# A change to a kernel

A Trainium2 kernel in raw Bass for eight cores. Each change is traced through the code before it is run; then its result is given, and at the end why.

## The inputs

From the reference program:

~~~python
kernel_name = 'mk_conv_preact_d4_conv_nchw128_921e75'
~~~

The reference program's inputs, by name, type and shape, before any split over the cores:

~~~text
x: float32 [4, 128, 128, 128]
L0_conv_ln_w: float32 [128]
L0_conv_ln_b: float32 [128]
L0_conv_W_in: float32 [512, 128]
L0_conv_conv_w: float32 [256, 4]
L0_conv_conv_b: float32 [256]
L0_conv_W_xproj: float32 [40, 256]
L0_conv_W_dt: float32 [256, 8]
L0_conv_b_dt: float32 [256]
L0_conv_A_log: float32 [256, 16]
L0_conv_D: float32 [256]
L0_conv_W_out: float32 [128, 256]
L1_conv_w_kg: float32 [36, 32, 3, 3]
L1_conv_b_kg: float32 [36]
L1_conv_w_pw: float32 [128, 32, 1, 1]
L1_conv_b_pw: float32 [128]
L2_conv_weight: float32 [8, 128, 128, 3, 3]
L2_conv_bias_e: float32 [8, 128]
L2_conv_fc_w: float32 [8, 128]
L2_conv_fc_b: float32 [8]
L2_conv_se_w1: float32 [16, 128]
L2_conv_se_w2: float32 [128, 16]
L3_conv_weight: float32 [128, 128, 3, 3]
L3_conv_conv_bias: float32 [128]
L3_conv_bias: float32 [1]
~~~

## The kernel

This version passes the check below. Parts that the changes do not touch are left out, as marked.

~~~python
from contextlib import ExitStack
import numpy as np
import concourse.bass as bass
from concourse import mybir
from concourse.bass import ds
F32 = mybir.dt.float32
F32R = mybir.dt.float32r
ALU = mybir.AluOpType
ACT = mybir.ActivationFunctionType
CORES = 8
BATCH, C, H, W = 4, 128, 128, 128
ROWS = 4
T = ROWS * W
TILES = H // ROWS
SPLIT = CORES // BATCH
OWN = TILES // SPLIT
HALVES = 2
DS = 16
D_CONV = 4
QUADS = 4
STATES = 4
GROUPS = DS // STATES
UNITS = HALVES * GROUPS
NUNITS = UNITS * TILES
X_BUFS, DA_BANKS, ZS_BUFS, U_BUFS = 5, 3, 3, 2
# ... lines 26 to 33 stand in the diff
KERNELS = 4 * TAPS
MODES = 16
RING, SPECTRUM_RING = 2, 4
BC_BANKS = 4
WINS1, W2_AT, W3_AT, CONV_AT = 3, 6, 6, 5
DFT_LAG, KEEP_LAG, NORM_LEAD = 2, 3, 2
WINDOW_AT = OWN + 4, OWN + 5
BY_COLUMNS_AT, LOW_AT, JOIN_AT, REST_AT = (4, 5, 6), 0, (1, 3), 6
PADW = W + 2
LN_EXP = "natural_log_exp_and_others"
SILU = "silu_and_others"
# ... lines 45 to 51 stand in the diff
def steps():
    return range(FIRST, LAST + 1)
def tile_at(w, stage):
    t, left = divmod(w - AT[stage], UNITS)
    return t if left == 0 and 0 <= t < TILES else None
# ... lines 57 to 66 stand in the diff
    return POOLED[n]
def vectored(n):
    return VECTORED[n]
def c_spread(g, n):
    return sum(on_pool(UNITS * t + g) or on_pool(UNITS * t + GROUPS + g) for t in range(n))
def held(q):
    return q % UNITS == UNITS - 1
def due(q):
    return q + 2 if on_pool(q) or held(q) else q + 1
def shape_tables():
    f = np.float64
    eye = np.eye(C, dtype=f)
    mean = np.full((C, C), 1.0 / C)
    group = np.kron(np.eye(C // 4), np.full((4, 4), 0.25))
    state_sel = np.zeros((C, DS))
    for n in range(DS):
        state_sel[C_ROW + STATES * (n % STATES) + n // STATES, n] = 1.0
    sum_sel = np.kron(np.eye(C // QUADS), np.ones((STATES, 1)))
    kernel_sel = np.zeros((C, KERNELS))
    for m in range(KERNELS):
        kernel_sel[m, m] = kernel_sel[64 + m, m] = 1.0
    shift_sel = np.zeros((C, 3, C))
    for kx in range(3):
        for m in range(KERNELS):
            shift_sel[KERNELS * kx + m, kx, m] = shift_sel[KERNELS * kx + m, kx, 64 + m] = 1.0
    two_pi = 2 * np.pi / W
    w, fr, hh = np.arange(W), np.arange(MODES), np.arange(H)
    fw = np.zeros((W, MODES, 2))
    fw[:, :, 0], fw[:, :, 1] = np.cos(two_pi * np.outer(w, fr)), -np.sin(two_pi * np.outer(w, fr))
    cos_h, sin_h = np.cos(two_pi * np.outer(hh, fr)), np.sin(two_pi * np.outer(hh, fr))
    fh = np.stack([np.stack([cos_h, -sin_h], 1), np.stack([sin_h, cos_h], 1)], 1)
    rot = np.zeros((2, 2, MODES, 2, MODES))
    for axis, phase in ((0, fr[None, :] + 0 * fr[:, None]), (1, fr[:, None] + 0 * fr[None, :])):
        for r in range(2):
            rot[axis, 0, :, r, :] = np.cos(two_pi * phase)
            rot[axis, 1, :, r, :] = (1, -1)[r] * np.sin(two_pi * phase)
    ta = np.zeros((4, 2, MODES, TILES, ROWS, 4, 2))
    for fy in range(4):
        c, s = (np.transpose(v.reshape(TILES, ROWS, MODES), (2, 0, 1)) for v in (cos_h, sin_h))
        ta[fy, 0, :, :, :, fy, 0], ta[fy, 1, :, :, :, fy, 0] = c, -s
        ta[fy, 0, :, :, :, fy, 1], ta[fy, 1, :, :, :, fy, 1] = s, c
    tb = np.zeros((4, ROWS, 4, 2, ROWS, W))
# ... lines 109 to 117 left out
        "t_shift_sel": shift_sel,
        "t_fw": fw.reshape(W, 32), "t_fh": fh.reshape(H, 64), "t_rot": rot.reshape(1, -1),
        "t_ta": ta.reshape(C, TILES * 32), "t_tb": np.stack([tb[:, :, 0], -tb[:, :, 1]], 1).reshape(C, T),
    }
def build(nc, io, out):
    ctx = ExitStack()
    with ctx:
        def sb(name, shape, dt=F32):
            return ctx.enter_context(nc.sbuf_tensor(name, shape, dt))
        def sem(name):
            return ctx.enter_context(nc.semaphore(name))
        xres = sb("xres", [C, (H + 2) * W])
        square = sb("square", [C, 4 * C])
        ident, center, meanmat, groupmat = (square[:, C * k:C * (k + 1)] for k in range(4))
        c_sel = sb("c_sel", [C, GROUPS, C])
        sum_sel = sb("sum_sel", [C, C // QUADS])
        hl = [sb(f"hl{p}", [C, T], F32R) for p in range(2)]
        w_c = sb("w_c", [C, D_CONV, HALVES * C])
        w_z = sb("w_z", [C, HALVES * C])
        w_x = sb("w_x", [C, HALVES, C])
        w_dt = sb("w_dt", [C, HALVES, C])
        w_out = sb("w_out", [C, HALVES, C])
        w_skip = sb("w_skip", [C, HALVES, C])
        a_neg = sb("a_neg", [C, UNITS * QUADS])
        state = sb("state", [C, UNITS * QUADS])
        cols = sb("cols", [C, 64])
        (ln_w, ln_b, eps_gn, b_kg, b_pw, b_e, b_l3, b_one) = (cols[:, k:k + 1] for k in range(8))
        x_bias, z_bias, conv_b, row_on, d_skip = (cols[:, 8 + 2 * k:10 + 2 * k] for k in range(5))
        dt_one, cen_bias = row_on[:, 0:1], row_on[:, 1:2]
        gmean, grstd, dmean, gvar, se, avg, se_mid, se_exp, glog, spare, gshift = (
            cols[:, 18 + k:19 + k] for k in range(11))
        mv = cols[:, 30:32]
        neg_mean, neg_dmean, totals = cols[:, 56:57], cols[:, 57:58], cols[:, 58:60]
        conv_w = cols[:, 32:40].rearrange("p (h k) -> p h k", h=HALVES)
        w_sum, u_bias = (cols[:, lo:lo + 8].rearrange("p (k h) -> p k h", h=HALVES) for lo in (40, 48))
        ones = sb("ones", [C, 1])
        stats = sb("stats", [C, TILES, 6])
        tile_sums = sb("tile_sums", [C, 2, TILES])
        def carve(tensor):
            at = [0]
            def take(n):
                at[0] += n
# ... lines 160 to 166 stand in the diff
        def quads(n):
            return take(QUADS * n).rearrange("p (d t) -> p d t", d=QUADS)
        chain = [quads(T) for _ in range(X_BUFS)]
        delta_rep, du_rep = ([quads(T) for _ in range(HALVES)] for _ in range(2))
        b_sb = [take(T) for _ in range(GROUPS)]
        c_sb = {g: take(T) for g in (1, 2)}
        u, zs = [halves() for _ in range(U_BUFS)], [halves() for _ in range(ZS_BUFS)]
        delta, tmp = halves(), halves()
        du = tmp
# ... lines 176 to 182 stand in the diff
        arena = sb("arena", [C, 24324 + ROWS * PAIRS - RING * TAPS * T])
        take = carve(arena)
        take_early = carve(w_c.rearrange("p k c -> p (k c)"))
        kernel_sel = take_early(KERNELS)
        w_kg, shift_sel = (take_early(3 * C).rearrange("p (k m) -> p k m", k=3) for _ in range(2))
        w_pw = take_early(C)
        w2 = take(TAPS * C).rearrange("p (k o) -> p k o", k=TAPS)
        w3 = take(TAPS * C).rearrange("p (k o) -> p k o", k=TAPS)
        se_w1, se_w2 = take(C), take(C)
        tab_a = take(OWN * 32)
        tab_b = take(T)
        fw, fh, rot = take(2 * MODES), take(4 * MODES), take(4 * T)
        win = [take(6 * PADW).rearrange("p (r w) -> p r w", r=6) for _ in range(2)]
        out_buf = [take(T) for _ in range(2)]
        over = take(2 * T)
        gated = [over[:, T * k:T * (k + 1)] for k in range(2)]
        win.append(over[:, 0:6 * PADW].rearrange("p (r w) -> p r w", r=6))
        dft_flat = take(TILES * C)
        w_half = [dft_flat[:, 0:TAPS * C].rearrange("p (k o) -> p k o", k=TAPS), w2]
        w_mid = [v.rearrange("p (k o) -> p k o", k=6) for v in (
            dft_flat[:, TAPS * C:(TAPS + 6) * C], w_c.rearrange("p k c -> p (k c)")[:, 0:6 * C])]
        w_parts = []
        for w, mid in zip((w2, w3), w_mid):
            outer = w.rearrange("p (y x) o -> p x y o", x=3)
            w_parts.append([outer[:, 0], outer[:, 2], mid[:, 0:3, :], mid[:, 3:6, :]])
        dft_wt = dft_flat.rearrange("p (f c) -> p f c", f=2 * MODES)
        rot_tmp = gated[0]
        lower_half = take(1)
        mid2 = take(ROWS * PAIRS).rearrange("p (r j) -> p r j", r=ROWS)
        o_t = take(T).rearrange("p (j k) -> p j k", j=4)
        ta = [take(32) for _ in range(2)]
        low = [take(C) for _ in range(2)]
        w_hl = [sb(f"w_hl{k}", [C, 3 * len(PRODUCTS), C], F32R) for k in range(2)]
        tap_sel = w_hl[0][:, 0:TAPS, :]
        SIZE = len(PRODUCTS) * WIN_ROWS * PAIRS
        def transformed(flat):
            return flat.rearrange("p (c r j) -> p c r j", c=len(PRODUCTS), r=WIN_ROWS)
        v_parts = [sb(f"v_part{k}", [C, SIZE], F32R)[:, :] for k in range(2)]
        by_column = [v[:, 0:ROWS * PADW].rearrange("p (r w) -> p r w", r=ROWS) for v in v_parts]
        shift_rounded = v_parts[0][:, ROWS * PADW:ROWS * PADW + 3 * C].rearrange("p (k m) -> p k m", k=3)
        with nc.sbuf_tensor("over", [C, RING * TAPS * T], F32) as over:
            prods = [over[:, TAPS * T * p:TAPS * T * (p + 1)].rearrange("p (k t) -> p k t", k=TAPS) for p in range(2)]
# ... lines 225 to 232 left out
        bank = [ctx.enter_context(nc.psum_tensor(f"bank{k}", [C, T], F32)) for k in range(8)]
        work0, work1 = bank[0], bank[1]
        da_ps, c_ps, mid_ps, y_ps = bank[0:DA_BANKS], bank[3], bank[4:6], bank[6:8]
# ... lines 236 to 238 left out
        names = """weights_in kernels_in late_in prep_pool prep_dve prep_pe prep_act
# ... lines 240 to 242 left out
            sp_ready delta_ready du_ready skip_done cbc_ready drive_ready da_ready ct_ps ct_ready ht_ready tprod_ready
# ... lines 244 to 251 left out
        S = {n: sem(n) for n in names}
        x_first = [sem(f"x_first{k}") for k in range(8)]
        delta_in, du_in = ([sem(f"{n}_in{h}") for h in range(HALVES)] for n in ("delta", "du"))
        b_in, c_in = [sem(f"b_in{g}") for g in range(GROUPS)], {g: sem(f"c_in{g}") for g in c_sb}
        stored = [sem(f"stored{p}") for p in range(2)]
        def px(i, rows=ROWS, up=0):
            return xres[:, ds(W * (1 - up) + T * i, rows * W)]
# ... lines 259 to 279 left out
        rep_done, spread_done = 16 * QUADS, 16 * STATES
        block = ctx.enter_context(nc.Block())
        @block.sync
        def _(sp):
# ... lines 284 to 290 left out
            def replicate(t, h, src, dst, signal):
                for d in range(QUADS):
                    part = src[32 * d:32 * (d + 1), h, :].unsqueeze(1).broadcast_to([32, STATES, T])
                    sp.dma_start(dst[h][:, d, :], part).then_inc(signal[h], 16)
            def spread(dst, t, row, signal):
                for s in range(STATES):
                    part = dts[t % 2][row + STATES * s:row + STATES * s + 1, :].unsqueeze(1).broadcast_to([1, 32, T])
                    sp.dma_start(dst[s::STATES, :], part).then_inc(signal, 16)
            for w in steps():
                for g in range(GROUPS):
                    t = tile_at(w, f"b{g}")
                    if t is not None:
                        sp.wait_ge(S["dts_ready"], t + 1)
                        if t:
                            sp.wait_ge(S["drive_ready"], UNITS * (t - 1) + GROUPS + g + 1)
                        spread(b_sb[g], t, B_ROW + g, b_in[g])
                for g in c_sb:
                    t = tile_at(w, f"c{g}")
                    if t is not None and c_spread(g, t + 1) > c_spread(g, t):
                        sp.wait_ge(S["dts_ready"], t + 1)
                        if t:
                            sp.wait_ge(S["pprod_ready"], pooled(UNITS * (t - 1) + GROUPS + g + 1))
                        spread(c_sb[g], t, C_ROW + g, c_in[g])
                for h in range(HALVES):
                    t = tile_at(w, f"rep{h}")
                    if t is not None:
                        sp.wait_ge(S["delta_ready"], t + 1)
                        if t:
                            sp.wait_ge(S["da_ready"], QUADS * (UNITS * (t - 1) + GROUPS * (h + 1)))
                        replicate(t, h, delta, delta_rep, delta_in)
                        sp.wait_ge(S["du_ready"], t + 1)
                        if t:
                            sp.wait_ge(S["drive_ready"], UNITS * (t - 1) + GROUPS * (h + 1))
                        replicate(t, h, du, du_rep, du_in)
            sp.wait_ge(S["xc_ready"], HALVES * TILES)
            for dst, src in kernels:
                sp.dma_start(dst, src).then_inc(S["kernels_in"], 16)
            sp.wait_ge(S["x0_upd"], TILES)
            for dst, src in late:
                sp.dma_start(dst, src).then_inc(S["late_in"], 16)
            for i in range(TILES):
                sp.wait_ge(S["dftw_ready"], i + 1)
                sp.dma_start(dft_wt[ROWS * i:ROWS * (i + 1), :, :], dft_w[:, i, :]).then_inc(S["dftt_ready"], 16)
            def store(i, p, seen, left):
                sp.wait_ge(S["out_ready"], i + 1)
                sp.dma_start(out[:, T * i:T * (i + 1)], out_buf[p]).then_inc(stored[p], 16)
            tiles(store, OWN)
            for p in range(2):
                sp.wait_ge(stored[p], 16 * (OWN // 2))
        @block.tensor
        def _(pe):
            def mm(dst, lhs, rhs, start=True, stop=True):
                return pe.matmul(dst, lhs, rhs, start=start, stop=stop)
            pe.wait_ge(S["weights_in"], loaded)
            for k in range(4):
                last_mm = mm(bank[2][:, k:k + 1], w_in_raw[:, C * k:C * (k + 1)], ln_b)
            last_mm.then_inc(S["prep_pe"], 1)
            def group_norm(layer):
                s = layer + 1
                pe.wait_ge(S["mv_ready"], s)
                mm(work0[:, 0:1], groupmat, mv[:, 0:1]).then_inc(S["gmean_ps"], 1)
                pe.wait_ge(S["gvar_ready"], s)
                mm(work1[:, 0:1], groupmat, gvar).then_inc(S["gvar_ps"], 1)
            group_norm(0)
            pe.wait_ge(S["center_ready"], 1)
            mm(work1[:, 1:2], center, gmean).then_inc(S["cenb_ps"], 1)
            pe.wait_ge(S["prep_dve"], D_CONV + 2)
            pe.wait_ge(S["prep_pool"], 3)
            def bcast_c(q):
                t, k = divmod(q, UNITS)
# ... lines 361 to 368 stand in the diff
                if t:
                    pe.wait_ge(S["gate_done"], HALVES * (t - 1) + h + 1)
                mm(y_ps[h][:, :], w_skip[:, h, :], u[t % U_BUFS][:, h, :], stop=False).then_inc(S["skip_done"], 1)
            def sums(q):
                h, n = divmod(q % UNITS, GROUPS)
                if on_pool(q):
                    pe.wait_ge(S["pprod_ready"], pooled(q + 1))
                else:
                    pe.wait_ge(S["prod_ready"], vectored(q + 1))
                for d in range(QUADS):
                    m = mm(y_ps[h][32 * d:32 * (d + 1), :], sum_sel[:, :], chain[q % X_BUFS][:, d, :],
                           start=False, stop=(n == GROUPS - 1))
                m.then_inc(S["sums_done"], 1)
            def turn_rates(t):
                pe.wait_ge(S["dts_ready"], t + 1)
# ... lines 384 to 409 stand in the diff
                pe.wait_ge(S["xn_ready"], t + 1)
                if t and h == 1:
                    pe.wait_ge(S["ct_ready"], t)
                for k in range(D_CONV):
                    m = mm(mid_ps[h][:, :], w_c[:, k, C * h:C * (h + 1)], xn[:, k:k + T],
                           start=(k == 0), stop=(k == D_CONV - 1))
                m.then_inc(S["xc_ready"], 1)
            for w in steps():
                t = tile_at(w, "silu")
                if t is not None:
                    for n, h in enumerate((1, 0)):
                        pe.wait_ge(S["u_ready"], HALVES * t + n + 1)
                        mm(mid_ps[h][:, :], w_z[:, C * h:C * (h + 1)], xn[:, D_CONV - 1:]).then_inc(S["z_ready"], 1)
                t = tile_at(w, "turn")
                if t is not None:
                    turn_rates(t)
# ... lines 426 to 435 stand in the diff
                    turned_sums(q, 3)
                for q in (w - 2, w - 1):
                    if unit(q) is not None and not on_act(q) and due(q) == w:
                        sums(q)
                for h in range(HALVES):
                    t = tile_at(w, f"skip{h}")
                    if t is not None:
                        skip(t, h)
# ... lines 444 to 450 stand in the diff
                        turned_sums(q, b)
                t = tile_at(w, "project")
                if t is not None:
                    pe.wait_ge(S["gate_done"], HALVES * (t + 1))
                    pe.wait_ge(S["delta_ready"], min(t + 3, TILES))
                    pe.wait_ge(S["ct_ready"], min(t + 2, TILES))
                    mm(mid_ps[1][:, :], ident, px(t), stop=False)
                    for h in range(HALVES):
                        m = mm(mid_ps[1][:, :], w_out[:, h, :], zs[t % ZS_BUFS][:, h, :], start=False, stop=(h == 1))
                    m.then_inc(S["proj_ready"], 1)
                t = tile_at(w, "norm_in")
                if t is not None:
                    if t:
                        pe.wait_ge(S["delta_ready"], t)
                    mm(mid_ps[0][:, :], center, px(t)).then_inc(S["cen_ready"], 1)
                t = tile_at(w, "variance")
                if t is not None:
                    pe.wait_ge(S["sq_ready"], t + 1)
                    if t >= 3:
                        pe.wait_ge(S["x0_upd"], t - 2)
                    mm(mid_ps[1][:, :], meanmat, sq).then_inc(S["var_ready"], 1)
                for h in range(HALVES):
                    t = tile_at(w, f"xc{h}")
                    if t is not None:
                        convolved(t, h)
                t = tile_at(w, "xdbl")
                if t is not None:
                    pe.wait_ge(S["zs_ready"], HALVES * t + 1)
                    for h in range(HALVES):
                        m = mm(mid_ps[1][:, :], w_x[:, h, :], u[t % U_BUFS][:, h, :], start=(h == 0), stop=(h == 1))
                    m.then_inc(S["xdbl_ready"], 1)
                t = tile_at(w, "dt")
                if t is not None:
                    pe.wait_ge(S["zs_ready"], HALVES * (t + 1))
                    pe.wait_ge(S["dts_ready"], t + 1)
# ... lines 486 to 492 stand in the diff
            def by_columns(t, ky):
                if ky == 0:
                    pe.wait_ge(S["win1"], t + 1)
                m = mm(bank[2][:, :].rearrange("p (r w) -> p r w", r=ROWS), w_kg[:, ky, :],
                       win[t % WINS1][:, ky:ky + ROWS, 1:W + 1], start=(ky == 0), stop=(ky == 2))
                if ky == 2:
                    m.then_inc(S["bycol_ps"], 1)
            def join_columns(t, part):
                pe.wait_ge(S["byhigh_ready" if part == 0 else "bylow_ready"], t + 1)
                for kx in range(3):
                    m = mm(bank[3][:, :].rearrange("p (r w) -> p r w", r=ROWS), shift_rounded[:, kx, :],
                           by_column[part][:, :, kx:kx + W], start=(part == 0 and kx == 0), stop=(part == 1 and kx == 2))
                if part == 1:
                    m.then_inc(S["kern_ready"], 1)
            def pointwise(t, p):
                pe.wait_ge(S["x1_upd"], t + 1)
                mm(bank[p][:, :], w_pw[:, :], prods[p][:, TAPS - 1, :], stop=False)
                pe.wait_ge(S["sump_ready"], t + 1)
                mm(bank[p][:, :], w_pw[:, :], prods[p][:, 0, :], start=False).then_inc(S["pw_ready"], 1)
            def pointwise_tap(t, p, k):
                if k == 0:
                    pe.wait_ge(S["x1_upd"], t + 1)
                pe.wait_ge(S["prod1_ready"], TAPS * t + k + 1 + BC_BANKS)
                m = mm(bank[p][:, :], w_pw[:, :], prods[p][:, k, :], start=(k == 0), stop=(k == TAPS - 1))
                if k == TAPS - 1:
                    m.then_inc(S["pw_ready"], 1)
            for ky in range(3):
                by_columns(0, ky)
            pe.wait_ge(S["selectors"], 1)
            for part in range(2):
                join_columns(0, part)
            for ky in range(3):
                by_columns(1, ky)
            def tile1(t, p, seen, left):
                for k in range(TAPS):
                    if k == 0:
                        pe.wait_ge(S["kl_ready"], t + 1)
                    pe.wait_ge(S["prod1_ready"], TAPS * t + k + 1)
                    mm(bank[4 + (TAPS * t + k) % BC_BANKS][:, :], tap_sel[:, k, :], hl[p][:, :]).then_inc(S["bc_ready"], 1)
                    if not left and k >= BC_BANKS:
                        pointwise_tap(t, p, k - BC_BANKS)
                    if left and k in JOIN_AT:
                        join_columns(t + 1, JOIN_AT.index(k))
                    if left == 2 and k in BY_COLUMNS_AT:
                        by_columns(t + 2, BY_COLUMNS_AT.index(k))
# ... lines 538 to 545 left out
            mm(work0[:, 0:1], se_w1, avg).then_inc(S["se1_ps"], 1)
            pe.wait_ge(S["se1_ready"], 1)
            mm(work1[:, 0:1], se_w2, se_mid).then_inc(S["se2_ps"], 1)
            def conv(t, p, layer, stop=True):
# ... lines 550 to 552 left out
                for c in range(len(PRODUCTS)):
                    dst = conv_ps[layer][p][c // 2][:, ROWS * PAIRS * (c % 2):ROWS * PAIRS * (c % 2 + 1)]
                    for ky in range(3):
                        for w_part, x_part in ((0, 0), (0, 1), (1, 0)):
                            m = mm(dst.rearrange("p (r j) -> p r j", r=ROWS), w_hl[w_part][:, 3 * c + ky, :],
# ... lines 558 to 566 left out
            def turn_rows(t):
# ... lines 568 to 574 left out
                for r in range(ROWS):
                    m = pe.transpose(bank[k][:, W * r:W * (r + 1)], g_norm[k][:, W * r:W * (r + 1)], ident)
                m.then_inc(S["rowt_ps"], 1)
            def dft_rows(t):
# ... lines 579 to 582 left out
                for r in range(ROWS):
                    m = mm(bank[4 + k][32 * r:32 * (r + 1), 0:C], fw, row_t[k][:, W * r:W * (r + 1)])
# ... lines 585 to 591 left out
            for fy in range(MODES):
                mm(work0[:, 32 * fy:32 * (fy + 1)], dft_wt[:, 2 * fy, :], fh[:, 0:32], stop=False)
                m = mm(work0[:, 32 * fy:32 * (fy + 1)], dft_wt[:, 2 * fy + 1, :], fh[:, 32:64], start=False)
# ... lines 595 to 598 left out
            for k in range(TAPS):
# ... lines 600 to 602 left out
                for j in range(4):
                    m = mm(o_ps[j][:, 0:C], x_tap[:, k, C * j:C * (j + 1)], w3[:, k, :],
                           start=(k == 0), stop=(k == TAPS - 1))
            m.then_inc(S["o_ps"], 1)
            def low_rows(t, p):
                pe.wait_ge(S["ta_ready"], t + 1)
                for j in range(4):
                    m = mm(low_ps[p][32 * j:32 * (j + 1), 0:C], ta[p], o_t[:, j, :])
                m.then_inc(S["low_ps"], 1)
            pe.wait_ge(S["o_ready"], 1)
            low_rows(0, 0)
            def tile3(t, p, seen, left):
                if seen == 2:
                    conv(t, p, 3, False)
                if left:
                    low_rows(t + 1, 1 - p)
                pe.wait_ge(S["low_ready"], t + 1)
                mm(conv_ps[3][p][0][:, :], low[p], tab_b, start=False).then_inc(S["conv3_ready"], 1)
            tiles(tile3, OWN)
        @block.scalar
        def _(act):
            act.wait_ge(S["prep_pool"], 1)
            for dst, src in loads:
                act.dma_start(dst, src).then_inc(S["weights_in"], 16)
            act.preload_act_table_set(LN_EXP)
            act.wait_ge(S["weights_in"], loaded)
            act.activation(a_neg[:, :], a_neg[:, :], ACT.Exp).then_inc(S["prep_act"], 1)
            def group_norm(layer):
                s = layer + 1
                act.wait_ge(S["gvar_ps"], s)
                act.activation(glog, work1[:, 0:1], ACT.Ln, bias=eps_gn).then_inc(S["glog_ready"], 1)
                act.wait_ge(S["glog_ready"], s)
                act.activation(grstd, glog, ACT.Exp, scale=-0.5).then_inc(S["grstd_ready"], 1)
            group_norm(0)
            act.wait_ge(S["prep_dve"], D_CONV + 2)
            act.wait_ge(S["prep_pool"], 3)
            def save(q):
                k = q % UNITS
                act.wait_ge(S["scan_ready"], QUADS * (q + 1))
                act.activation(state[:, QUADS * k:QUADS * (k + 1)].unsqueeze(2),
                               chain[q % X_BUFS][:, :, T - 1:T], ACT.Copy).then_inc(S["st_saved"], 1)
            def decay(i):
                q, d = divmod(i, QUADS)
                t, k = divmod(q, UNITS)
                h = k // GROUPS
                act.wait_ge(delta_in[h], rep_done * (t + 1))
                if i >= DA_BANKS:
                    act.wait_ge(S["scan_ready"], i - DA_BANKS + 1)
# ... lines 651 to 663 stand in the diff
                if t >= U_BUFS:
                    act.wait_ge(S["skip_done"], HALVES * (t - U_BUFS + 1))
                    act.wait_ge(S["du_ready"], t - U_BUFS + 1)
                for n, h in enumerate((1, 0)):
                    act.wait_ge(S["xc_ready"], HALVES * t + n + 1)
                    first = D_CONV - 1 if t == 0 else 0
                    for c in range(first):
                        act.activation(u[t % U_BUFS][:, h, c:c + 1], mid_ps[h][:, c:c + 1], ACT.Silu,
                                       bias=u_bias[:, c, h:h + 1])
                    act.activation(u[t % U_BUFS][:, h, first:T], mid_ps[h][:, first:T], ACT.Silu,
                                   bias=u_bias[:, D_CONV - 1, h:h + 1]).then_inc(S["u_ready"], 1)
                if t >= ZS_BUFS:
                    act.wait_ge(S["proj_ready"], t - ZS_BUFS + 1)
                for n, h in enumerate((1, 0)):
                    act.wait_ge(S["z_ready"], HALVES * t + n + 1)
                    act.activation(zs[t % ZS_BUFS][:, h, :], mid_ps[h][:, :], ACT.Silu,
                                   bias=z_bias[:, h:h + 1]).then_inc(S["zs_ready"], 1)
                act.preload_act_table_set(LN_EXP)
            def after_decay(w, n):
                t = tile_at(w, "norm_in")
                if t is not None and n == 0 and t:
                    act.wait_ge(S["xn_ready"], t)
                    act.wait_ge(S["z_ready"], HALVES * t)
                    act.activation(xn[:, 0:D_CONV - 1], xn[:, T:T + D_CONV - 1], ACT.Copy).then_inc(S["hist_done"], 1)
                if t is not None and n == 3:
                    act.wait_ge(S["cenb_ready"], 1)
                    act.wait_ge(S["cen_ready"], t + 1)
                    act.activation(sq, mid_ps[0][:, :], ACT.Square, bias=cen_bias).then_inc(S["sq_ready"], 1)
                t = tile_at(w, "variance")
                if t is not None and n == 1:
                    act.wait_ge(S["var_ready"], t + 1)
                    act.activation(rs, mid_ps[1][:, :], ACT.Ln, bias=eps_gn).then_inc(S["lnv_ready"], 1)
                if t is not None and n == 2:
                    act.wait_ge(S["lnv_ready"], t + 1)
                    act.activation(rs, rs, ACT.Exp, scale=-0.5).then_inc(S["rs_ready"], 1)
                t = tile_at(w, "xdbl")
                if t is not None and n == 1:
                    act.wait_ge(S["xdbl_ready"], t + 1)
                    if t >= 2:
                        act.wait_ge(S["cbc_ready"], vectored(UNITS * (t - 1)))
                        for signal in b_in:
                            act.wait_ge(signal, spread_done * (t - 1))
                        for g in c_sb:
                            if c_spread(g, t - 1):
                                act.wait_ge(c_in[g], spread_done * c_spread(g, t - 1))
                    act.activation(dts[t % 2], mid_ps[1][:, :], ACT.Identity, bias=dt_one).then_inc(S["dts_ready"], 1)
# ... lines 710 to 721 stand in the diff
                t = tile_at(w, "stats")
                if t is not None and n == 2:
                    keep_squares(t)
                t = tile_at(w, "dt")
                if t is not None and n < HALVES:
                    if t:
                        act.wait_ge(du_in[n], rep_done * t)
                    act.wait_ge(S["dt_ready"], HALVES * t + n + 1)
                    act.activation(tmp[:, n, :], mid_ps[n][:, :], ACT.Exp).then_inc(S["exp_done"], 1)
                if t is not None and n == 2:
                    act.wait_ge(S["exp_done"], HALVES * (t + 1))
                    act.activation(tmp, tmp, ACT.Ln, bias=1.0).then_inc(S["sp_ready"], 1)
            def keep_sum(t):
                act.wait_ge(S["proj_ready"], t + 1)
                act.activation(px(t), mid_ps[1][:, :], ACT.Copy,
                               accum_out=tile_sums[:, 0, t:t + 1]).then_inc(S["x0_upd"], 1)
            def keep_squares(t):
                act.wait_ge(S["x0_upd"], t + 1)
                act.wait_ge(S["neg_ready"], 1)
                act.wait_ge(S["xn_ready"], min(t + 4, TILES))
                act.activation(sq, px(t), ACT.Square, bias=neg_mean,
                               accum_out=tile_sums[:, 1, t:t + 1]).then_inc(S["stats_done"], 1)
            for w in steps():
                q = unit(w)
                if q is not None:
                    save(q)
                t = tile_at(w, "silu")
                if t is not None:
                    gates(t)
                for n in range(QUADS):
                    i = QUADS * (w + 1) + DA_BANKS + n
                    if 0 <= i < QUADS * NUNITS:
                        decay(i)
                    after_decay(w, n)
            group_norm(1)
            def high_columns(t):
                act.wait_ge(S["bycol_ps"], t + 1)
                act.activation(by_column[0][:, :, 1:W + 1], bank[2][:, :].rearrange("p (r w) -> p r w", r=ROWS),
                               ACT.Copy).then_inc(S["byhigh_ready"], 1)
            def high_kernels(t, p):
                act.wait_ge(S["kern_ready"], t + 1)
                act.activation(hl[p][:, :], bank[3][:, :], ACT.Identity, bias=b_kg).then_inc(S["kh_ready"], 1)
            def fill_window(dst, t):
                first, last = int(t == 0), WIN_ROWS - int(t == TILES - 1)
                for r in range(WIN_ROWS):
                    if not first <= r < last:
                        act.activation(dst[:, r, 1:W + 1], ident, ACT.Copy, scale=0.0)
                return act.activation(dst[:, first:last, 1:W + 1],
                                      px(t, WIN_ROWS, 1).rearrange("p (r w) -> p r w", w=W)[:, first:last, :],
                                      ACT.Identity, scale=grstd, bias=gshift)
# ... lines 772 to 782 left out
            def tile1(t, p, seen, left):
                if t + WINS1 - 1 < TILES:
                    window1(t + WINS1 - 1)
                if t == W2_AT:
                    act.wait_ge(S["late_in"], LATE)
                    act.activation(w_half[0], w2, ACT.Copy, scale=0.5).then_inc(S["w_halved"], 1)
# ... lines 789 to 793 left out
            def round_weights(parts):
                for c, w in enumerate(parts):
                    a = act.activation(w_hl[0][:, 3 * c:3 * (c + 1), :], w, ACT.Copy)
# ... lines 797 to 811 left out
            act.activation(se_exp, work1[:, 0:1], ACT.Exp, scale=-1.0).then_inc(S["seexp_ready"], 1)
            def high_products(t, p, layer):
# ... lines 814 to 816 left out
                act.activation(v_hl[p][0], v_win[p], ACT.Copy).then_inc(S[f"v_high{layer}"], 1)
            def copy_m2(t, layer):
# ... lines 819 to 821 left out
                act.activation(mid2, conv_ps[layer][t % 2][1][:, ROWS * PAIRS:].rearrange("p (r j) -> p r j", r=ROWS),
                               ACT.Copy).then_inc(S[f"mid_ready{layer}"], 1)
            window2(1, 1)
            def tile2(t, p, seen, left):
# ... lines 826 to 830 left out
                if t == W3_AT:
                    act.wait_ge(S["w_split"], 1)
                    act.activation(w_half[1], w3, ACT.Copy, scale=0.5).then_inc(S["w_halved"], 1)
# ... lines 834 to 839 left out
            def normalise_tile(t):
# ... lines 841 to 844 left out
                act.activation(g_norm[k], px(t), ACT.Identity, scale=grstd, bias=gshift).then_inc(S["g3_lower"], 1)
            def copy_turned(t):
# ... lines 847 to 850 left out
                act.activation(row_t[k], bank[k][:, :], ACT.Copy).then_inc(S["rowt_ready"], 1)
# ... lines 852 to 858 left out
            for j in range(4):
                a = act.activation(o_t[:, j, :], o_ps[j][:, 0:C], ACT.Copy)
            a.then_inc(S["o_ready"], 1)
            def tile3(t, p, seen, left):
# ... lines 863 to 865 left out
                act.activation(low[p], low_ps[p][:, 0:C], ACT.Copy).then_inc(S["low_ready"], 1)
# ... lines 867 to 871 left out
        def _(pool):
# ... lines 873 to 876 left out
            for k in range(GROUPS):
                pool.tensor_copy(c_sel[:, k, :].rearrange("p (r j) -> p r j", j=STATES),
                                 state_sel_raw[:, STATES * k:STATES * (k + 1)].unsqueeze(1).broadcast_to([C, 32, STATES]))
            for h in range(HALVES):
                pool.tensor_scalar(w_skip[:, h, :], ident, d_skip[:, h:h + 1], None, ALU.mult)
# ... lines 882 to 886 left out
            for w in steps():
# ... lines 888 to 892 left out
                if q is not None:
                    t, k = divmod(q, UNITS)
                    h, g = divmod(k, GROUPS)
                    pool.wait_ge(b_in[g], spread_done * (t + 1))
                    pool.wait_ge(du_in[h], rep_done * (t + 1))
                    if q >= X_BUFS:
                        pool.wait_ge(S["sums_done"], q - X_BUFS + 1)
                    pool.tensor_tensor(chain[q % X_BUFS], du_rep[h],
# ... lines 901 to 903 left out
                if q is not None and on_pool(q):
                    t, k = divmod(q, UNITS)
                    g = k % GROUPS
                    pool.wait_ge(c_in[g], spread_done * c_spread(g, t + 1))
                    pool.wait_ge(S["st_saved"], q + 1)
                    x = chain[q % X_BUFS]
# ... lines 910 to 955 left out
        def _(dve):
# ... lines 957 to 1027 left out
            def pad_rows():
                for r in (0, H + 1):
                    dve.tensor_scalar(xres[:, W * r:W * (r + 1)], ident, 0.0, gmean, ALU.mult,
# ... lines 1031 to 1038 left out
            def scan(q, d):
                k = q % UNITS
                i = QUADS * q + d
                dve.wait_ge(S["da_ready"], i + 1)
                if d == 0:
                    dve.wait_ge(S["drive_ready"], q + 1)
                    if q >= UNITS:
                        dve.wait_ge(S["st_saved"], q - UNITS + 1)
                x = chain[q % X_BUFS][:, d, :]
# ... lines 1048 to 1050 left out
            def read_out(q):
                dve.wait_ge(S["cbc_ready"], vectored(q + 1))
                dve.wait_ge(S["st_saved"], q + 1)
                x = chain[q % X_BUFS]
                dve.tensor_tensor(x, x, c_ps[:, :].unsqueeze(1).broadcast_to([C, QUADS, T]),
                                  ALU.mult).then_inc(S["prod_ready"], 1)
            def after_scan(w, d):
                t = tile_at(w, "xn")
                if t is not None and d == 1:
# ... lines 1060 to 1065 left out
                    dve.scalar_tensor_tensor(out=xn[:, D_CONV - 1:], in0=mid_ps[0][:, :], scalar=cen_bias, in1=rs,
                                             op0=ALU.add, op1=ALU.mult).then_inc(S["xn_ready"], 1)
                t = tile_at(w, "delta")
                if t is not None and d == 1:
                    dve.wait_ge(S["sp_ready"], t + 1)
                    for h in range(HALVES):
                        if t:
                            dve.wait_ge(delta_in[h], rep_done * t)
                        a = dve.scalar_tensor_tensor(out=delta[:, h, :], in0=tmp[:, h, :], scalar=LINEAR_FROM,
                                                     in1=mid_ps[h][:, :], op0=ALU.min, op1=ALU.max)
                    a.then_inc(S["delta_ready"], 1)
                q = unit(w - 1)
                if q is not None and held(q) and not on_pool(q) and d == 0:
                    read_out(q)
                q = unit(w)
                if q is not None and not on_pool(q) and not on_act(q) and not held(q) and d == (2 if q % UNITS == 0 else 3):
                    read_out(q)
            for w in steps():
# ... lines 1084 to 1088 left out
                for h in range(HALVES):
                    t = tile_at(w, f"gate{h}")
                    if t is not None:
                        dve.wait_ge(S["sums_done"], UNITS * t + GROUPS * (h + 1))
# ... lines 1093 to 1173 left out
            def outputs(t, p, layer, bias):
                product = [b[:, lo:lo + ROWS * PAIRS] for b in conv_ps[layer][p] for lo in (0, ROWS * PAIRS)]
                m0, m3, m1, _ = (v.rearrange("p (r j) -> p r j", r=ROWS) for v in product)
# ... lines 1177 to 1224 left out
            for t in range(TILES + KEEP_LAG):
# ... lines 1226 to 1235 left out
                if t in WINDOW_AT:
                    dve.wait_ge(S["own_rows"], t - OWN + 1)
                    window(WINDOW_AT.index(t), WINDOW_AT.index(t), "win3")
# ... lines 1239 to 1275 left out
def kernel(**inputs):
# ... lines 1277 to 1285 left out
    a_log = x["L0_conv_A_log"].reshape(HALVES, QUADS, 32, GROUPS, STATES).transpose(2, 4, 0, 3, 1).reshape(C, -1)
    dt_cols, bc_cols = x["L0_conv_W_xproj"].T[:, 0:8], x["L0_conv_W_xproj"].T[:, 8:40]
    b_cols, c_cols = (v.reshape(HALVES * C, GROUPS, STATES).transpose(0, 2, 1).reshape(HALVES * C, DS)
                      for v in (bc_cols[:, 0:DS], bc_cols[:, DS:]))
# ... lines 1290 to 1293 left out
    for g in range(4):
        rows = slice(32 * g, 32 * (g + 1))
        for kx in range(3):
            at_kx = KERNELS * kx + TAPS * g
            w_kg[rows, :, at_kx:at_kx + TAPS] = kg[g, kx]
        w_pw[rows, rows] = x["L1_conv_w_pw"].reshape(4, 32, 32)[g].T
# ... lines 1300 to 1323 left out
    for core in range(CORES):
        image, half = divmod(core, SPLIT)
# ... lines 1326 to 1336 left out
    for core in range(CORES):
        image, half = divmod(core, SPLIT)
        y[image, :, half] = done.results[core]["out"]
    return y.reshape(BATCH, C, H, W)
~~~

## The check

Each version is built for the chip and then run in the instruction-level simulator with its race detector on. The run must end, and the outputs must be finite and agree with the reference within bounds. A version can fail by a data race, a semaphore race, a deadlock, NaN or inf, wrong values, a read of memory that it has not written, or a refusal by the build. The simulator fills memory that was never written with NaN and refuses most reads of bytes that still belong to an earlier tile.

## Change 1, to the kernel above

~~~diff
--- before.py
+++ after.py
@@ -26,8 +26,8 @@
 B_ROW, C_ROW, ONE_ROW = 32, 48, 96
 LINEAR_FROM = 20.0
 TAPS = 9
-TURNED, BLOCKS = 3, T // C
-TURN_AT = {(0, 0): 0, (0, 1): 1, (0, 3): 2, (1, 1): 3}
+TURNED, BLOCKS = (6, 3), T // C
+TURN_AT = {3: {(0, 0): 0, (0, 1): 1, (0, 3): 2, (1, 1): 3}, 6: {(0, 1): 0, (0, 3): 1, (1, 0): 2, (1, 1): 3}}
 PRODUCTS = (0, 3, 1, 2)
 PAIRS = W // 2
 WIN_ROWS = ROWS + 2
@@ -45,7 +45,7 @@
 AT = {
     "norm_in": -12, "variance": -11, "xn": -10, "xc1": -10, "xc0": -9, "silu": -8,
     "xdbl": -7, "dt": -6, "delta": -5, "du": -4, "rep0": -4, "rep1": -2,
-    "b0": -4, "b1": -3, "b2": -2, "b3": -2, "c1": -1, "c2": 0,
+    "b0": -4, "b1": -3, "b2": -2, "b3": -2, "c1": 3, "c2": 0,
     "turn": -2, "skip0": -1, "skip1": 3, "gate0": 6, "gate1": 10, "project": 12, "stats": 15,
 }
 FIRST, LAST = min(AT.values()), NUNITS - UNITS + max(AT.values())
@@ -57,10 +57,11 @@
 def unit(q):
     return q if 0 <= q < NUNITS else None
 def on_pool(q):
-    t, k = divmod(q, UNITS)
-    return k in (2, 6) or (k == 1 and t % 2 == 1)
+    return q % UNITS in (2, 5)
 def on_act(q):
-    return q % UNITS == TURNED
+    return q % UNITS in TURNED
+def turned(q):
+    return sum(on_act(j) for j in range(q))
 POOLED = [sum(on_pool(j) for j in range(n)) for n in range(NUNITS + 1)]
 VECTORED = [sum(not on_pool(j) and not on_act(j) for j in range(n)) for n in range(NUNITS + 1)]
 def pooled(n):
@@ -160,7 +161,7 @@
                 assert at[0] <= tensor.shape[1], (at, tensor.shape)
                 return tensor[:, at[0] - n:at[0]]
             return take
-        with nc.sbuf_tensor("arena0", [C, 31280], F32) as arena0:
+        with nc.sbuf_tensor("arena0", [C, 31296], F32) as arena0:
             take = carve(arena0)
         def halves(n=T):
             return take(HALVES * n).rearrange("p (h t) -> p h t", h=HALVES)
@@ -176,7 +177,7 @@
         xn = take(T + D_CONV)[:, 0:T + D_CONV - 1]
         dts = [take(T) for _ in range(2)]
         sq = rs = take(T)
-        c_turned = take(BLOCKS * STATES).rearrange("p (b s) -> p b s", b=BLOCKS)
+        c_turned = take(BLOCKS * len(TURNED) * STATES).rearrange("p (b m s) -> p b m s", b=BLOCKS, s=STATES)
         w_in_raw = arena0[:, 0:4 * C]
         conv_rows = arena0[:, 4 * C:4 * C + D_CONV * HALVES * C].rearrange("p (k c) -> p k c", k=D_CONV)
         state_sel_raw = arena0[:, 12 * C:12 * C + DS]
@@ -361,8 +362,8 @@
                 pe.wait_ge(S["dts_ready"], t + 1)
                 if vectored(q):
                     pe.wait_ge(S["prod_ready"], vectored(q))
-                if k == TURNED + 1:
-                    pe.wait_ge(S["tprod_ready"], BLOCKS * (t + 1))
+                if turned(q):
+                    pe.wait_ge(S["tprod_ready"], BLOCKS * turned(q))
                 mm(c_ps[:, :], c_sel[:, k % GROUPS, :], dts[t % 2]).then_inc(S["cbc_ready"], 1)
             def skip(t, h):
                 pe.wait_ge(S["u_ready"], HALVES * (t + 1))
@@ -384,26 +385,26 @@
                 pe.wait_ge(S["lnv_ready"], min(t + 2, TILES))
                 if t >= 2:
                     pe.wait_ge(S["x0_upd"], t - 1)
+                rows = ident[:, C_ROW:C_ROW + DS].rearrange("p (s g) -> p g s", s=STATES)[:, 2:4, :]
                 for b in range(BLOCKS):
-                    m = mm(mid_ps[1][:, STATES * b:STATES * (b + 1)], dts[t % 2][:, C * b:C * (b + 1)],
-                           ident[:, C_ROW + TURNED:C_ROW + DS:STATES])
+                    m = mm(mid_ps[1][:, 2 * STATES * b:2 * STATES * (b + 1)].rearrange("p (m s) -> p m s", s=STATES),
+                           dts[t % 2][:, C * b:C * (b + 1)], rows)
                 m.then_inc(S["ct_ps"], 1)
             def turn_block(q, b):
-                t = q // UNITS
                 if b == 0:
                     pe.wait_ge(S["scan_ready"], QUADS * (q + 1))
                     pe.wait_ge(S["prod_ready"], vectored(q))
                 else:
-                    pe.wait_ge(S["tprod_ready"], BLOCKS * t + b)
+                    pe.wait_ge(S["tprod_ready"], BLOCKS * turned(q) + b)
                 for d in range(QUADS):
                     m = pe.transpose(c_ps[:, C * d:C * (d + 1)], chain[q % X_BUFS][:, d, C * b:C * (b + 1)], ident)
                 m.then_inc(S["ht_ready"], 1)
             def turned_sums(q, b):
-                t, h = q // UNITS, q % UNITS // GROUPS
-                pe.wait_ge(S["tprod_ready"], BLOCKS * t + b + 1)
+                h = q % UNITS // GROUPS
+                pe.wait_ge(S["tprod_ready"], BLOCKS * turned(q) + b + 1)
                 for s in range(STATES):
                     m = mm(y_ps[h][:, C * b:C * (b + 1)], chain[q % X_BUFS][:, s, C * b:C * (b + 1)], ident,
-                           start=False, stop=(b == BLOCKS - 1 and s == STATES - 1))
+                           start=False, stop=(q % UNITS == GROUPS - 1 and b == BLOCKS - 1 and s == STATES - 1))
                 if b == BLOCKS - 1:
                     m.then_inc(S["sums_done"], 1)
             def convolved(t, h):
@@ -426,10 +427,12 @@
                 q = unit(w)
                 if q is not None and on_act(q):
                     turn_block(q, 0)
-                if q is not None and not on_pool(q) and not on_act(q) and q % UNITS != TURNED + 1:
+                if q is not None and not on_pool(q) and not on_act(q) and q % UNITS not in (4, 7):
                     bcast_c(q)
                 q = unit(w - 1)
                 if q is not None and on_act(q):
+                    if q % UNITS == 6:
+                        turn_block(q, 2)
                     turn_block(q, 3)
                 q = unit(w - 2)
                 if q is not None and on_act(q):
@@ -444,7 +447,8 @@
                 q = unit(w)
                 if q is not None and on_act(q):
                     turn_block(q, 1)
-                    turn_block(q, 2)
+                    if q % UNITS == 3:
+                        turn_block(q, 2)
                 q = unit(w - 1)
                 if q is not None and on_act(q):
                     for b in range(BLOCKS - 1):
@@ -486,7 +490,7 @@
                     for h in range(HALVES):
                         mm(mid_ps[h][:, :], w_dt[:, h, :], dts[t % 2]).then_inc(S["dt_ready"], 1)
                 q = unit(w)
-                if q is not None and q % UNITS == TURNED + 1:
+                if q is not None and q % UNITS in (4, 7):
                     bcast_c(q)
             pe.wait_ge(S["kernels_in"], KERNELS_IN)
             group_norm(1)
@@ -651,13 +655,13 @@
                 act.activation(da_ps[i % DA_BANKS][:, :], delta_rep[h][:, d, :], ACT.Exp,
                                scale=a_neg[:, QUADS * k + d:QUADS * k + d + 1]).then_inc(S["da_ready"], 1)
             def turned_product(q, b):
-                t = q // UNITS
-                act.wait_ge(S["ht_ready"], BLOCKS * t + b + 1)
+                t, m = q // UNITS, TURNED.index(q % UNITS)
+                act.wait_ge(S["ht_ready"], BLOCKS * turned(q) + b + 1)
                 act.wait_ge(S["ct_ready"], t + 1)
-                turned = c_ps[:, :].rearrange("p (m s) -> p s m", s=STATES)
+                h_t = c_ps[:, :].rearrange("p (m s) -> p s m", s=STATES)
                 for s in range(STATES):
-                    a = act.activation(chain[q % X_BUFS][:, s, C * b:C * (b + 1)], turned[:, s, :], ACT.Copy,
-                                       scale=c_turned[:, b, s:s + 1])
+                    a = act.activation(chain[q % X_BUFS][:, s, C * b:C * (b + 1)], h_t[:, s, :], ACT.Copy,
+                                       scale=c_turned[:, b, m, s:s + 1])
                 a.then_inc(S["tprod_ready"], 1)
             def gates(t):
                 act.preload_act_table_set(SILU)
@@ -710,12 +714,13 @@
                 t = tile_at(w, "turn")
                 if t is not None and n == 0:
                     act.wait_ge(S["ct_ps"], t + 1)
-                    act.activation(c_turned, mid_ps[1][:, 0:BLOCKS * STATES].rearrange("p (b s) -> p b s", b=BLOCKS),
+                    act.activation(c_turned, mid_ps[1][:, 0:2 * BLOCKS * STATES].rearrange("p (b m s) -> p b m s", b=BLOCKS, s=STATES),
                                    ACT.Copy).then_inc(S["ct_ready"], 1)
                 for later in range(2):
                     q = unit(w - later)
-                    if q is not None and on_act(q) and (later, n) in TURN_AT:
-                        turned_product(q, TURN_AT[later, n])
+                    at = TURN_AT[q % UNITS] if q is not None and on_act(q) else {}
+                    if (later, n) in at:
+                        turned_product(q, at[later, n])
                 t = tile_at(w, "project")
                 if t is not None and n == 2:
                     keep_sum(t)
~~~

### Trace

1. Hunks in order.
- `TURNED` becomes `(6, 3)` and `TURN_AT` a table per unit.
- AT: `c1` moves from -1 to 3; `turn` stays at -2.
- `on_pool` is now units 2 and 5; `on_act` is 3 and 6; `turned(q)` counts turned units.
- arena0 grows by 16 words; `c_turned` goes from 16 to 32 words, viewed `(b m s)`.
- PE: `bcast_c` waits on `tprod_ready`; `turn_rates` writes 32 columns of `mid_ps[1]`; `turn_block` and `turned_sums` count with `turned(q)`; block 2 of unit 6 moves to the next step; units 4 and 7 broadcast at step end.
- ACT: `turned_product` picks `m`; the `c_turned` copy is widened; the dispatch uses the new table.

2. Does the column choice match the index? `rows` views the 16 identity columns as (g, s) and keeps g = 2, 3. Unit 6 has group 6 % 4 = 2 and `TURNED.index(6)` = 0; unit 3 has group 3 and index 1. They match. Each matmul writes 8 columns and four blocks write 32, the width that ACT reads. The shapes agree.

3. Space. Named tensors beside arena0: xres 16640, square 512, c_sel 512, sum_sel 32, hl 1024, w_c 1024, w_z 256, four weights 1024, a_neg and state 64, cols 64, ones 1, stats 192, tile_sums 64, in all 21409 words. With 31296 that is 52705 words = 210820 bytes, against about 208 KiB. About 2 KB remains. Inside arena0 both the take and the arena grow by 16, so the carve assert keeps its margin.

4. Does `sums_done` still count units in order? PE issues unit 0 at w=1, 1 at w=2, 2 at w=4 (pool, q+2), 3 at w=5 through `turned_sums(q, 3)`, 4 at w=5 after it, 5 at w=7, 6 at w=8, 7 at w=9 (held), 8 at w=9 after 7. The order is 0 to 8. gate0 of tile 0 at w=6 wants 4 and gate1 at w=10 wants 8; both are available earlier. A middle tile shifts by 8 and the last is the same.

5. Bank 3 and a possible deadlock. For unit 6 of tile 0, turned(6) = 1. PE at w=6 runs `turn_block(6,0)` on `scan_ready` 28 and `prod_ready` 3 (units 0, 1, 4), then block 1 on `tprod_ready` 5. ACT raises 5 at w=6, n=1, after `ht_ready` 5. ACT raises 6 at n=3. PE at w=7 runs block 2 on 6; ACT at w=7, n=0 raises 7; PE runs block 3; ACT at n=1 raises 8; PE at the end of w=7 runs `bcast_c(7)` on 4*turned(7) = 8. Unit 8's broadcast waits for `prod_ready` vectored(8), raised by `read_out(7)` at w=8, d=0, ahead of `read_out(8)` at d=2. No engine waits on something queued behind itself. For unit 3, `turned(3)` = 0 gives thresholds 1, 2, 3 and unit 4 waits for 4, as before.

6. `mid_ps[1]` reuse at w=6: PE `turn_rates(1)`, then ACT's copy at n=0, then `convolved` for xc1 of tile 2 waits `ct_ready` 2. The matmul into the bank is ordered behind the copy.

7. `c1` at w = 8t+3: the spread waits `dts_ready` t+1 and, for t > 0, `pprod_ready` pooled(8(t-1)+6), which includes unit 5 of the previous tile. `c_spread(1, n)` is now n, once per tile, and both the pool wait and the `dts` overwrite wait use it. This closes. The pool's own step offsets are partly left out.

8. Now the lifetime of `c_turned`, one buffer with no index on t. Which tile does it hold when unit 6 reads it? `tile_at(w, "turn")` is divmod(w + 2, 8):
- w=-2 gives t=0
- w=6 gives t=1
- w=14 gives t=2

ACT writes it at n == 0 of those steps. Unit 3 of tile 0 reads at w=3 and 4, between the writes at -2 and 6, which is sound. Unit 6 of tile 0 reads at w=6, n=1 and n=3, and w=7, n=0 and n=1, all behind the write at w=6, n=0 of tile 1's values.

9. Do the waits catch this? `turned_product` has `act.wait_ge(S["ct_ready"], t + 1)`, with t = q // UNITS = 0, so it asks for 1. That count was reached at w=-2. The copy at w=6 raises the semaphore to 2, and nothing on ACT waits for 2 before the products. Other waits after the copy: `decay(32)` asks `scan_ready` 30, fed by decays issued before the copy, and `ht_ready` 5 comes from `turn_block(6,0)`, which PE issues before it waits on `ct_ready` 2. Neither carries completion of the copy. (The decay lines between the visible ones are shown; no other wait appears.)

10. Does ACT's own queue order it? The Trainium skill's VectorE page says program order on one engine does not make a read after write safe, and names a ScalarE result used as the next op's `scale` operand as read stale. Here `scale=c_turned[:, b, m, s:s + 1]` is such an operand. The kernel itself puts `lnv_ready` and `glog_ready` waits between two ACT instructions for this. So write and read of the same bytes are unordered: a data race in tile 0, unit 6.

11. And the values: if the copy has landed, unit 6 of tile 0 is multiplied by C of tile 1, and so on up to tile 30; only tile 31, with no later turn, uses its own C. The result would be finite and wrong. That follows on every schedule in which the copy lands first, but it is seen only at the end, in the comparison.

12. Weighing: order of sums, bank 3, `mid_ps[1]`, spreads and space close. The fault is the single `c_turned`, overwritten at w=6, n=0 before unit 6's products and read without a wait for that overwrite. The detector should meet the unordered pair during the run, before the outputs are compared; wrong values are the runner-up. The forecast is a data race.

Verdict before the run: it fails with a data race (chance of passing: 3 in 100).

### Result

The version failed with a data race.

~~~text
RaceCondition: Single-core race (core 0)
READ(arena0) without proper synchronization with prior op WRITE(arena0) which is Activation instruction #113, but this READ is only synchronized with Activation instructions through #108.
Prior Instruction I-11439 : ACT Activation wait:S[ct_ps]>=2 out=[dt.float32@arena0_set+30724:[[31296, 128], [1, 32]]] in=[dt.float32@bank5_set:[[512, 128], [1, 32]], 0, 1, 0] func=ActivationFunctionType.Copy  update:S[ct_ready]++1
Current Instruction I-11445 : ACT Activation wait:S[ct_ready]>=1 out=[dt.float32@arena0_set+2048:[[31296, 128], [1, 128]]] in=[dt.float32@bank3_set:[[512, 128], [4, 128]], 0, dt.float32@arena0_set+30724:[[31296, 128], [1, 1]], 0] func=ActivationFunctionType.Copy 
~~~

## Trying a fix

Step 8 found it. Instruction #113, waiting for `ct_ps` 2, fills `c_turned` with tile 1; unit 6 of tile 0 reads the same words under `ct_ready` 1, synchronized only through #108. Waiting longer would still give the wrong C, so each tile parity needs its own buffer.

~~~diff
--- before.py
+++ after.py
@@ -162,5 +162,5 @@
                 return tensor[:, at[0] - n:at[0]]
             return take
-        with nc.sbuf_tensor("arena0", [C, 31296], F32) as arena0:
+        with nc.sbuf_tensor("arena0", [C, 31328], F32) as arena0:
             take = carve(arena0)
         def halves(n=T):
@@ -178,5 +178,6 @@
         dts = [take(T) for _ in range(2)]
         sq = rs = take(T)
-        c_turned = take(BLOCKS * len(TURNED) * STATES).rearrange("p (b m s) -> p b m s", b=BLOCKS, s=STATES)
+        c_turned = [take(BLOCKS * len(TURNED) * STATES).rearrange("p (b m s) -> p b m s", b=BLOCKS, s=STATES)
+                    for _ in range(2)]
         w_in_raw = arena0[:, 0:4 * C]
         conv_rows = arena0[:, 4 * C:4 * C + D_CONV * HALVES * C].rearrange("p (k c) -> p k c", k=D_CONV)
@@ -662,5 +663,5 @@
                 for s in range(STATES):
                     a = act.activation(chain[q % X_BUFS][:, s, C * b:C * (b + 1)], h_t[:, s, :], ACT.Copy,
-                                       scale=c_turned[:, b, m, s:s + 1])
+                                       scale=c_turned[t % 2][:, b, m, s:s + 1])
                 a.then_inc(S["tprod_ready"], 1)
             def gates(t):
@@ -715,5 +716,5 @@
                 if t is not None and n == 0:
                     act.wait_ge(S["ct_ps"], t + 1)
-                    act.activation(c_turned, mid_ps[1][:, 0:2 * BLOCKS * STATES].rearrange("p (b m s) -> p b m s", b=BLOCKS, s=STATES),
+                    act.activation(c_turned[t % 2], mid_ps[1][:, 0:2 * BLOCKS * STATES].rearrange("p (b m s) -> p b m s", b=BLOCKS, s=STATES),
                                    ACT.Copy).then_inc(S["ct_ready"], 1)
                 for later in range(2):
~~~

Tile t is read by w=8t+7, and its buffer is rewritten only at 8t+14, behind `ct_ps`, which PE raises after waiting for all of tile t's `tprod_ready` counts. The wait for `ct_ready` t+1 then covers the right copy. Both take and arena grow by 32 words; 52737 words are 210948 bytes, under the limit of about 208 KiB. The main risk is a second fault, hidden so far, in the left-out Pool steps or the later tiles. Chance of passing: 85 in 100.

The patched version passed the check.

The run confirms that the build takes the larger arena, that the race is gone and that the outputs agree with the reference; it was not run on a chip. The patch cures the fault: both turned units read their own tile's C. It adds no wait and gives up only 32 words of `arena0`, 128 bytes per partition. The feared second fault in the left-out Pool steps did not show. The try says that each tile parity needs its own buffer; that is one cure, and a copy issued after the previous tile's last read could be another if `mid_ps[1]` is free there.

## Why change 1 failed

The deciding rule is that a later ScalarE instruction that reads an earlier ScalarE instruction's result needs a wait that covers it, or an explicit drain. It comes from the message, and the Trainium skill's VectorE page measures it for a ScalarE accumulator output that the next op uses as `scale`.

A chip would be harmed, because the later blocks get the next tile's C (not run). For block 0 nothing waits for the copy, so old bytes are not ruled out; the page measures the very next op, while here the activation of `decay(32)` stands between. In the passing kernel only unit 3 read the buffer, at w = 3 and 4, between the writes at w = -2 and 6.

The trace in hindsight. Steps 8 to 10 decided it. One remark in step 9 is false: it says that no other wait appears, but `decay(32)` also waits for `delta_in[0]`. That count comes from tile 1's replicated delta and does not depend on the copy, so the conclusion stands. Step 10 is too wide where it calls this operand the skill's case: `c_turned` is a plain output, not an accumulator output, and its first reader is not the next op. The missing wait that it names is still what the message reports.

Steps 9 and 11 stop short. At w = 6 PE waits for `ct_ready` 2 in `convolved` before it issues `turn_block(6, 2)` at w = 7. Blocks 2 and 3 are therefore ordered behind tile 1's copy. Block 1 is ordered too: `turn_block(6, 1)` waits for `tprod_ready` 5, raised by block 0's last product, which stands behind the copy in ACT's in-order queue, and the message counts such order as "through" an instruction. Blocks 1 to 3 get the wrong C on every schedule, and only block 0 races. That second fault, wrong values, is absent from the patched version, which keeps each tile's C in its own slot.

Step 7 rested partly on left-out Pool lines. The patched version keeps the step order, spreads and bank use that steps 4 to 7 closed, and it passed.

To carry over. When a new reader of a once-per-tile buffer sits later in the pipeline, list the steps of every write and read. Check whether the next tile's write is issued before the last read, since a wait for count t + 1 is then already met and names the older write.
